# A change to a kernel

A Trainium2 kernel in Tile. Each change is traced through the code before it is run; then its result is given, and at the end why.

## The inputs

From the reference program:

~~~python
kernel_name = 'mk_conv_seq_d1_conv_nchw512_3e84c6'
def setup_inputs(seed: int = 0):
    np.random.seed(seed)
    _w = jnp.asarray
    def _rec_inputs():
        import jax
        import jax.numpy as jnp
        _gk = jax.random.key(seed)
        x = -0.0001732 + 1 * jax.random.normal(jax.random.fold_in(_gk, 1), (4, 512, 48, 48), jnp.float32)
        return x
    x = _rec_inputs()
    def _L0_conv_setup():
        import math
        import jax, jax.numpy as jnp
        import numpy as np
        EPS = 1e-05
        NUM_GROUPS = 32
        def _group_norm(x, scale, bias):
            b, c, h, w = x.shape
            xr = x.reshape(b, NUM_GROUPS, c // NUM_GROUPS, h, w)
            mean = xr.mean(axis=(2, 3, 4), keepdims=True)
            var = xr.var(axis=(2, 3, 4), keepdims=True)
            xn = ((xr - mean) * jax.lax.rsqrt(var + EPS)).reshape(b, c, h, w)
            return xn * scale[None, :, None, None] + bias[None, :, None, None]
        key = jax.random.key(seed)
        ks = jax.random.split(key, 4)
        B, C, H, W = (4, 512, 48, 48)
        return {'x': jax.random.normal(ks[0], (B, C, H, W), dtype=jnp.float32), 'gn_scale': jnp.ones((C,), dtype=jnp.float32), 'gn_bias': jnp.zeros((C,), dtype=jnp.float32), 'qkv_w': jax.random.normal(ks[1], (3 * C, C), dtype=jnp.float32) * (1.0 / math.sqrt(C)), 'qkv_b': jnp.zeros((3 * C,), dtype=jnp.float32), 'proj_w': jax.random.normal(ks[2], (C, C), dtype=jnp.float32) * (1.0 / math.sqrt(C)), 'proj_b': jnp.zeros((C,), dtype=jnp.float32), 'num_heads': 8}
    _L0_conv_all = _L0_conv_setup()
    _L0_conv_in = {k: v for k, v in _L0_conv_all.items() if k in ('gn_scale', 'gn_bias', 'qkv_w', 'qkv_b', 'proj_w', 'proj_b', )}
    del _L0_conv_all
    return {
        "x": x,
        "L0_conv_gn_scale": _L0_conv_in["gn_scale"],
        "L0_conv_gn_bias": _L0_conv_in["gn_bias"],
        "L0_conv_qkv_w": _L0_conv_in["qkv_w"],
        "L0_conv_qkv_b": _L0_conv_in["qkv_b"],
        "L0_conv_proj_w": _L0_conv_in["proj_w"],
        "L0_conv_proj_b": _L0_conv_in["proj_b"],
    }
~~~

## The kernel

This version passes the check below. Parts that the changes do not touch are left out, as marked.

~~~python
import math
from collections import deque
from contextlib import ExitStack
import numpy as np
import concourse.bass as bass
import concourse.tile as tile
from concourse import mybir
from concourse._compat import with_exitstack
from concourse.masks import make_identity
F32 = mybir.dt.float32
F32R = mybir.dt.float32r
F16 = mybir.dt.float16
I32 = mybir.dt.int32
AF = mybir.ActivationFunctionType
ALU = mybir.AluOpType
AX = mybir.AxisListType
PSUM = bass.MemoryType.PSUM
DRAM = bass.MemoryType.DRAM
B, C, T = 4, 512, 48 * 48
HEADS, D = 8, 64
GROUP = C // 32
EPS = 1e-5
P = 128
NC = C // P
NPAIR = HEADS // 2
NG = B * NPAIR
NT = T // P
SCALE = float(np.float16(1.0 / math.sqrt(math.sqrt(D))))
BURST = 3
BEHIND = 2
LAG = 2
GTB = 384
GNB = T // GTB
GTPB = GTB // P
QB = 512
QBLOCKS = [(o, min(QB, T - o)) for o in range(0, T, QB)]
NQ = len(QBLOCKS)
SUM_MIN, SUM_MAX = 256.0, 60000.0
IDLE = {"sync": 62, "scalar": 27, "gpsimd": 64, "tensor": 190}
# ... lines 40 to 51 left out
):
    nc = tc.nc
    const = ctx.enter_context(tc.tile_pool(name="const", bufs=1))
    xpool = ctx.enter_context(tc.tile_pool(name="xpool", bufs=2))
    blkp = ctx.enter_context(tc.tile_pool(name="blkp", bufs=2))
    apool = ctx.enter_context(tc.tile_pool(name="apool", bufs=5))
    ppool = ctx.enter_context(tc.tile_pool(name="ppool", bufs=4))
    work = ctx.enter_context(tc.tile_pool(name="work", bufs=2))
    ps_s = ctx.enter_context(tc.tile_pool(name="ps_s", bufs=2, space=PSUM))
    ps_av = ctx.enter_context(tc.tile_pool(name="ps_av", bufs=1, space=PSUM))
    ps_m = ctx.enter_context(tc.tile_pool(name="ps_m", bufs=2, space=PSUM))
    ps_w = ctx.enter_context(tc.tile_pool(name="ps_w", bufs=1, space=PSUM))
    def load_x(b):
        chunks = []
        for c in range(NC):
            t = xpool.tile([P, T], F32, tag=f"x{c}", name=f"x_{b}_{c}")
            for h in range(2):
                cols = bass.ts(h, T // 2)
                nc.sync.dma_start(t[:, cols], x[b, bass.ts(c, P), cols])
            chunks.append(t)
        return chunks
    xs = {0: load_x(0)}
    gsc = const.tile([P, NC], F32, name="gsc")
    gbi = const.tile([P, NC], F32, name="gbi")
    bqkv = const.tile([P, 3 * NC], F32, name="bqkv")
    bproj = const.tile([P, NC], F32, name="bproj")
    wqkv = const.tile([P, NC, 3 * C], F32, name="wqkv")
    wproj = const.tile([P, NC, C], F32, name="wproj")
# ... lines 80 to 83 left out
    for part in (1, 0, 2):
# ... lines 85 to 89 left out
    ident = const.tile([P, P], F16, name="ident")
    make_identity(nc, ident)
    gmat = const.tile([P, P // GROUP, GROUP], F32, name="gmat")
# ... lines 93 to 104 left out
    mhalf = const.tile([P, NC], F32, name="mhalf")
    nc.gpsimd.memset(mhalf, -0.5)
    bqk = const.tile([P, 2 * NC], F32, name="bqk")
    nc.vector.tensor_scalar(bqk, bqkv[:, : 2 * NC], SCALE, None, ALU.mult)
    kq = []
    for s in range(2):
        ke = const.tile([P, T], F16, name=f"ke{s}")
        ko = const.tile([P, T], F16, name=f"ko{s}")
        qe = const.tile([P, T], F16, name=f"qe{s}")
        qo = const.tile([P, T], F16, name=f"qo{s}")
        vv = const.tile([P, NT, 2, D + 1], F16, name=f"vv{s}")
# ... lines 116 to 121 left out
    sums = []
    for s in range(2):
        t = const.tile([P, GTB], F32, name=f"sums{s}")
# ... lines 125 to 127 left out
    def norm_items(b):
        mv = work.tile([P, NC, 2], F32, tag="mv", name=f"mv_{b}")
        items = []
        def chunk(c):
            st = work.tile([P, GNB, 6], F32, tag="st", name=f"st_{b}_{c}")
            for j in range(GNB):
                nc.vector.bn_stats(st[:, j, :], xs[b][c][:, bass.ts(j, GTB)])
            nc.vector.bn_aggr(mv[:, c, :], st.rearrange("p j s -> p (j s)"))
        def finish():
            pm = ps_w.tile([P, NC], F32, tag="pw", name=f"gmean_{b}")
            nc.tensor.matmul(pm, gmat2, mv[:, :, 0], start=True, stop=True)
            mean = work.tile([P, NC], F32, tag="gmean", name=f"mean_{b}")
            nc.vector.tensor_copy(mean, pm)
            dev = work.tile([P, NC], F32, tag="gdev", name=f"dev_{b}")
            nc.vector.tensor_tensor(dev, mv[:, :, 0], mean, ALU.subtract)
            dev2 = work.tile([P, NC], F32, tag="gdev2", name=f"dev2_{b}")
            nc.vector.tensor_tensor(dev2, dev, dev, ALU.mult)
            var = work.tile([P, NC], F32, tag="gvar", name=f"var_{b}")
            nc.vector.tensor_tensor(var, mv[:, :, 1], dev2, ALU.add)
            pv = ps_w.tile([P, NC], F32, tag="pw", name=f"gvar_{b}")
            nc.tensor.matmul(pv, gmat2, var, start=True, stop=True)
            veps = work.tile([P, NC], F32, tag="veps", name=f"veps_{b}")
            nc.vector.tensor_scalar(veps, pv, EPS, None, ALU.add)
            rstd = work.tile([P, NC], F32, tag="rstd", name=f"rstd_{b}")
            nc.gpsimd.tensor_tensor(rstd, veps, mhalf, ALU.pow)
            ga = work.tile([P, NC], F32, tag="ga", name=f"ga_{b}")
            nc.vector.tensor_tensor(ga, rstd, gsc, ALU.mult)
            mga = work.tile([P, NC], F32, tag="mga", name=f"mga_{b}")
            nc.vector.tensor_tensor(mga, mean, ga, ALU.mult)
            gb = work.tile([P, NC], F32, tag="gb", name=f"gb_{b}")
# ... lines 158 to 163 left out
    def pair_items(g):
        b, pr = divmod(g, NPAIR)
        ke, ko, qe, qo, vv = kq[g % 2]
        hn, pw = {}, {}
        items = []
        def load_hn(key, j):
            t = blkp.tile([P, NC, GTB], F32, tag="blk", name=f"hn_{g}_{key}")
# ... lines 171 to 181 left out
        def mm(part, key, c, name):
            if c == 0:
                pw[name] = ps_w.tile([P, GTB], F32, tag="pw", name=f"{name}_{g}")
            o = part * C + pr * P
            nc.tensor.matmul(
                pw[name],
                wqkv[:, c, o : o + P],
                hn[key][:, c, :],
                start=(c == 0),
                stop=(c == NC - 1),
            )
        def project(part, key, name, done):
            for c in range(NC):
                def one(c=c):
                    mm(part, key, c, name)
                    if c == NC - 1:
                        done(pw[name])
                items.append((0.64, one))
        def put_qk(part, j, even, odd):
            def done(ps):
                col = part * NPAIR + pr
                for lo, t in ((0, even), (D, odd)):
                    nc.scalar.activation(
                        t[lo : lo + D, bass.ts(j, GTB)],
                        ps[lo : lo + D, :],
                        AF.Identity,
                        bias=bqk[lo : lo + D, col : col + 1],
                        scale=SCALE,
                    )
            return done
        def put_v(j):
            def done(ps):
                vt = work.tile([P, GTB], F16, tag="vt", name=f"vt_{g}_{j}")
                col = 2 * NPAIR + pr
                nc.scalar.activation(vt, ps, AF.Identity, bias=bqkv[:, col : col + 1])
                pt = ps_w.tile([P, GTPB, 2, D], F16, tag="pw", name=f"vtr_{g}_{j}")
                for i in range(GTPB):
                    nc.tensor.transpose(
                        pt[:, i, :, :].rearrange("p h d -> p (h d)"),
                        vt[:, bass.ts(i, P)],
                        ident,
                    )
                nc.vector.tensor_copy(vv[:, bass.ts(j, GTPB), :, 0:D], pt)
            return done
        def max_tile(j, i, s, mx):
            t0 = (j * GTPB + i) * P
            for h, (q, k) in enumerate(((qe, ke), (qo, ko))):
                lo = h * D
                pm = ps_m.tile([P, GTB], F32, tag="pm", name=f"pm_{g}_{j}_{i}_{s}_{h}")
# ... lines 231 to 238 left out
        def put_max(j, mx):
            nm = work.tile([P, 2, GTPB], F32, tag="nm", name=f"nm_{g}_{j}")
            nc.vector.tensor_reduce(nm, mx, AX.X, ALU.max, negate=True)
            hl = work.tile([P, 2, GTPB, 2], F16, tag="hl", name=f"hl_{g}_{j}")
            nc.vector.tensor_copy(hl[:, :, :, 0], nm)
            nc.vector.tensor_tensor(hl[:, :, :, 1], nm, hl[:, :, :, 0], ALU.subtract)
            pt = ps_w.tile([P, GTB], F32, tag="pw", name=f"mt_{g}_{j}")
# ... lines 246 to 258 left out
        for j in range(GNB):
# ... lines 260 to 263 left out
            def new_mx(j=j, mx=mx):
                mx[0] = work.tile([P, 2, GTPB, GNB], F32, tag="mx", name=f"mx_{g}_{j}")
            items.append((0.0, new_mx))
            for i in range(GTPB):
                for s in range(GNB):
                    items.append(
                        (0.35, lambda j=j, i=i, s=s, mx=mx: max_tile(j, i, s, mx[0]))
                    )
            items.append((0.3, lambda j=j, mx=mx: put_max(j, mx[0])))
            items.append(("block", j))
        return items
    atts = {}
    def proj_items(b, j):
        cols = bass.ts(j, GTB)
        at, pw = {}, {}
        def load():
            at[0] = blkp.tile([P, NC, GTB], F32, tag="blk", name=f"a32_{b}_{j}")
            for c in range(NC):
                nc.gpsimd.tensor_copy(at[0][:, c, :], atts[b * NPAIR + c][:, cols])
        def one(o, c):
            if c == 0:
                pw[o] = ps_w.tile([P, GTB], F32, tag="pw", name=f"pr_{b}_{j}_{o}")
            nc.tensor.matmul(
                pw[o],
                wproj[:, c, bass.ts(o, P)],
                at[0][:, c, :],
                start=(c == 0),
                stop=(c == NC - 1),
            )
            if c == NC - 1:
                xt = xs[b][o][:, cols]
                nc.vector.scalar_tensor_tensor(
                    xt, pw[o], bproj[:, o : o + 1], xt, ALU.add, ALU.add
                )
                nc.sync.dma_start(out[b, bass.ts(o, P), cols], xt)
        items = [(0.0, load)]
        for o in range(NC):
            for c in range(NC):
                items.append((0.64, lambda o=o, c=c: one(o, c)))
        return items
    def attend(g, items):
        ke, ko, qe, qo, vv = kq[g % 2]
        heads = ((ke, qe, D + 2), (ko, qo, P))
        att = apool.tile([P, T], F16, tag="att", name=f"att_{g}")
        atts[g] = att
        steps = [(j, h, s) for j in range(GNB) for h in range(2) for s in range(NT // 2)]
        total = sum(w for w, _ in items) or 1.0
        done, nxt = 0.0, 0
        pt, av, avs = {}, {}, {}
        def scores(k):
            j, h, s = steps[k]
            kk, qq, rows = heads[h]
            ps = ps_s.tile([P, 2, 512], F32, tag="ps", name=f"ps_{g}_{k}")
            for i in range(2):
                nc.tensor.matmul(
                    ps[:, i, :GTB],
                    kk[0:rows, bass.ts(2 * s + i, P)],
                    qq[0:rows, bass.ts(j, GTB)],
                    start=True,
                    stop=True,
                )
            pt[k] = ppool.tile([P, 2, GTB], F16, tag="p", name=f"p_{g}_{k}")
            nc.scalar.activation(pt[k], ps[:, :, :GTB], AF.Exp)
        def values(k):
            j, h, s = steps[k]
            if s == 0:
                av[0] = ps_av.tile([D + 1, GTB], F32, tag="av", name=f"av_{g}_{j}_{h}")
            for i in range(2):
                nc.tensor.matmul(
                    av[0],
                    vv[:, 2 * s + i, h, :],
                    pt[k][:, i, :],
                    start=(s == 0 and i == 0),
                    stop=(s == NT // 2 - 1 and i == 1),
                )
            del pt[k]
            if s < NT // 2 - 1:
                return
            if h == 0:
                avs[j] = work.tile([P, GTB], F32, tag="avs", bufs=3, name=f"avs_{g}_{j}")
# ... lines 344 to 349 left out
            inv = work.tile([P, GTB], F32, tag="inv", name=f"inv_{g}_{j}")
            nc.vector.reciprocal(inv[0:97, :], sm[0:97, :])
            for jj in (j - 1, j):
                r = 64 * (jj % 2)
                ib = work.tile([P, GTB], F32, tag="ib", name=f"ib_{g}_{jj}")
# ... lines 355 to 358 left out
                )
        n = len(steps)
        for k in range(n + LAG):
            if k < n:
                scores(k)
            share = total * (k + 1) / (n - 4)
            while nxt < len(items) and done <= share:
                w, run = items[nxt]
                run()
                done += w
                nxt += 1
            if k >= LAG:
                values(k - LAG)
        while nxt < len(items):
            items[nxt][1]()
            nxt += 1
    def merged(items, at_block):
        found = []
        for it in items:
            if it[0] == "block":
                found += at_block(it[1])
            else:
                found.append(it)
        return found
    nothing = lambda j: []
    for _, run in norm_items(0) + merged(pair_items(0), nothing):
        run()
    last = B * NPAIR - 1
    for g in range(last + 1):
        b, pr = divmod(g, NPAIR)
        items = []
        if pr == 1 and b + 1 < B:
            xs[b + 1] = load_x(b + 1)
        if pr == 2 and b + 1 < B:
            items += norm_items(b + 1)
        if g < last:
            at_block = nothing
            if pr == 0 and b > 0:
# ... lines 397 to 415 left out
):
    nc = tc.nc
    RES = NC
    const = ctx.enter_context(tc.tile_pool(name="const", bufs=1))
    xpool = ctx.enter_context(tc.tile_pool(name="xpool", bufs=1))
    qkp = ctx.enter_context(tc.tile_pool(name="qkp", bufs=3))
    vpool = ctx.enter_context(tc.tile_pool(name="vpool", bufs=1))
    apool = ctx.enter_context(tc.tile_pool(name="apool", bufs=2 * NPAIR - 1))
    ppool = ctx.enter_context(tc.tile_pool(name="ppool", bufs=3))
    work = ctx.enter_context(tc.tile_pool(name="work", bufs=2))
    small = ctx.enter_context(tc.tile_pool(name="small", bufs=2))
    dram = ctx.enter_context(tc.tile_pool(name="dram", bufs=4, space=DRAM))
    ps_s = ctx.enter_context(tc.tile_pool(name="ps_s", bufs=3, space=PSUM))
    ps_av = ctx.enter_context(tc.tile_pool(name="ps_av", bufs=1, space=PSUM))
    ps_w = ctx.enter_context(tc.tile_pool(name="ps_w", bufs=1, space=PSUM))
    hn = {}
    SPARE = {(1, 2): lambda c: ("res", RES), (1, 3): lambda c: (f"a32_{c}", 1)}
    def load_x(b, j, c, engine):
        o, n = QBLOCKS[j]
        name = f"x_{b}_{c}_{j}"
        if (b, j) in SPARE:
            tag, bufs = SPARE[b, j](c)
            t = work.tile([P, n], F32, tag=tag, bufs=bufs, name=name)
        else:
            t = xpool.tile([P, n], F32, tag=f"x{c}_{j}", name=name)
        engine.dma_start(t, x[b, bass.ts(c, P), o : o + n])
        hn[b, c, j] = t
    def load_block(b, j):
        for c in range(NC):
            load_x(b, j, c, nc.sync)
    gsc = const.tile([P, NC], F32, name="gsc")
    gbi = const.tile([P, NC], F32, name="gbi")
    bqkv = const.tile([P, 3 * NC], F32, name="bqkv")
    bproj = const.tile([P, NC], F32, name="bproj")
    wqkv = const.tile([P, NC, 3 * C], F32, name="wqkv")
# ... lines 451 to 453 left out
    nc.gpsimd.dma_start(bproj, proj_b)
    def load_w(part, cols, engine):
        cols = slice(part * C + cols.start, part * C + cols.stop)
        engine.dma_start(
            wqkv[:, :, cols], qkv_wT[:, cols].rearrange("(c p) o -> p c o", p=P)
        )
    for c in range(NC):
        for j in range(NQ):
            load_x(0, j, c, nc.scalar if c == 0 and j % 2 else nc.sync)
        if c == 0:
            load_w(1, slice(0, P), nc.scalar)
            load_w(0, slice(0, P), nc.scalar)
    load_w(1, slice(P, C), nc.sync)
    load_w(0, slice(P, C), nc.sync)
    load_w(2, slice(0, C), nc.sync)
    bv = const.tile([P, C], F32, name="bv")
    brow = dram.tile([1, C], F32, tag="brow", bufs=1, name="brow")
    nc.sync.dma_start(
        brow.rearrange("a (n p) -> a n p", p=P),
        qkv_b[:, 2 * NC :].rearrange("p n -> n p").unsqueeze(0),
    )
    nc.sync.dma_start(bv, brow.to_broadcast((P, C)))
    whi = const.tile([P, NC, C], F32R, name="whi")
    wlo = const.tile([P, NC, C], F32R, name="wlo")
    wproj = {}
    def load_wproj(c):
        wproj[c] = work.tile([P, C], F32, tag="res", bufs=RES, name=f"wproj_{c}")
        nc.sync.dma_start(wproj[c], proj_wT[bass.ts(c, P), :])
    def split_wproj(c):
        w = wproj.pop(c)
        nc.vector.tensor_copy(whi[:, c, :], w)
        nc.vector.tensor_tensor(
            wlo[:, c, :], w, whi[:, c, :].bitcast(F32), ALU.subtract
        )
    mhalf = const.tile([P, 2], F32, name="mhalf")
    nc.gpsimd.memset(mhalf, -0.5)
    ones = const.tile([P, 1], F32, name="ones")
    nc.gpsimd.memset(ones, 1.0)
    ones16 = const.tile([P, D], F16, name="ones16")
    nc.gpsimd.memset(ones16, 1.0)
    share = const.tile([P, P // GROUP, GROUP], F32, name="share")
# ... lines 495 to 505 left out
    fine = const.tile([P, 2 * QB // P], F32, name="fine")
    nc.gpsimd.memset(fine, 1.0)
    alone = [True]
    def chain_bank(name):
        if alone[0]:
            return ps_s.tile([P, 2, QB], F32, tag="ps", name=name)[:, 0, :]
        return ps_w.tile([P, QB], F32, tag="pw", name=name)
    def small_bank(name):
        return ps_w.tile([P, QB], F32, tag="pw", name=name)
    stat, coef, ab = {}, {}, {}
    ALL = range(NC)
    SQ = 32
    NGROUP = SQ // GROUP
    moments = const.tile([P, 3, SQ], F32, name="moments")
    nc.gpsimd.memset(moments, 1.0)
    def stats(b, j, c):
        if b not in stat:
            stat[b] = small.tile([P, NC, NQ, 6], F32, tag="st", bufs=1, name=f"st_{b}")
        nc.vector.bn_stats(stat[b][:, c, j, :], hn[b, c, j])
    def aggregate(b, chunks=ALL):
        for c in chunks:
            nc.vector.bn_aggr(
                moments[:, 1:, c], stat[b][:, c].rearrange("p j s -> p (j s)")
            )
    def small_tile(n, tag):
        return small.tile([P, n], F32, tag=tag, bufs=1, name=tag)
    def group_scale(b, chunks=ALL):
# ... lines 533 to 539 left out
        veps = small_tile(NGROUP, "veps")
        nc.vector.tensor_scalar(veps, grouped[:, :, 1], EPS, None, ALU.add)
        rstd = small_tile(NGROUP, "rstd")
        nc.gpsimd.tensor_tensor(rstd, veps, mhalf, ALU.pow)
        both = small_tile(SQ * 2, "both").rearrange("p (s c) -> p s c", s=2)
        spread = both.rearrange("p s (g j) -> p s g j", g=NGROUP)
        nc.vector.tensor_copy(
            spread[:, 0], grouped[:, :, 0:1].to_broadcast((P, NGROUP, GROUP))
        )
        coef[b, chunks[0]] = both, spread, rstd
    def coefficients(b, chunks=ALL):
        both, spread, rstd = coef.pop((b, chunks[0]))
        nc.vector.tensor_copy(
            spread[:, 1], rstd.unsqueeze(2).to_broadcast((P, NGROUP, GROUP))
        )
        cols = small_tile(SQ * 2, "cols").rearrange("p (s c) -> p s c", s=2)
        nc.vector.transpose(cols, both)
        cs = slice(chunks[0], chunks[-1] + 1)
        ga, mga, gb = (
            small.tile([P, NC], F32, tag=f"{n}{chunks[0] % 2}", name=f"{n}_{b}")[:, cs]
# ... lines 560 to 566 left out
    def scale_bias(c, tag, col, mg):
        ga, gb = (small_tile(1, f"{n}_{tag}") for n in ("ga", "gb"))
        nc.vector.tensor_tensor(ga, col, gsc[:, c : c + 1], ALU.mult)
        nc.vector.tensor_scalar(gb, col, mg, gbi[:, c : c + 1], ALU.mult, ALU.add)
        ab[0, c] = ga, gb
    def shifted(c, tag, mean):
        mg = small_tile(1, f"mg_{tag}")
        nc.vector.scalar_tensor_tensor(
            mg, mean, -1.0, gsc[:, c : c + 1], ALU.mult, ALU.mult
        )
        return mg
    def by_scalar(t, scale, bias):
        nc.scalar.activation(t, t, AF.Identity, bias=bias, scale=scale)
    def by_vector(t, scale, bias):
        nc.vector.tensor_scalar(t, t, scale, bias, ALU.mult, ALU.add)
    def first_group(meanwhile):
        c = 0
# ... lines 584 to 586 left out
        pv = ps_s.tile([P, 2, QB], F32, tag="ps", name="first_vars")[:, 0, 0:1]
        dev, dev2, veps, rstd = (
            small_tile(1, f"first_{n}") for n in ("dev", "dev2", "veps", "rstd")
        )
        nc.tensor.matmul(pm, by, mean, start=True, stop=True)
        nc.tensor.matmul(pv, by, var, start=True, stop=False)
        nc.vector.tensor_tensor(dev, mean, pm, ALU.subtract)
        nc.vector.tensor_tensor(dev2, dev, dev, ALU.mult)
        nc.tensor.matmul(pv, by, dev2, start=False, stop=True)
        mg = shifted(c, "a", pm)
        small_first, then = hn[0, c, NQ - 1], hn[0, c, 0]
        by_scalar(small_first, gsc[:, c : c + 1], mg)
        by_scalar(then, gsc[:, c : c + 1], mg)
        nc.vector.tensor_scalar(veps, pv, EPS, None, ALU.add)
        nc.gpsimd.tensor_tensor(rstd, veps, mhalf[:, 0:1], ALU.pow)
        meanwhile()
# ... lines 603 to 605 left out
        for j in range(1, NQ - 1):
            by_scalar(hn[0, c, j], *ab[0, c])
    def next_group(c):
        tag = "ab"[c % 2]
        def by_group(t):
            return t.rearrange("p (g j) -> p g j", g=NGROUP)
        def to_channels(t):
            return t.unsqueeze(2).to_broadcast((P, NGROUP, GROUP))
        aggregate(0, (c,))
        turned = small_tile(SQ * 3, "turned")
# ... lines 616 to 619 left out
        veps, rstd = small_tile(NGROUP, "veps"), small_tile(NGROUP, "rstd")
        nc.vector.tensor_scalar(veps, grouped[:, :, 1], EPS, None, ALU.add)
        nc.gpsimd.tensor_tensor(rstd, veps, mhalf, ALU.pow)
        means, mean_cols = small_tile(SQ, "means"), small_tile(SQ, "mean_cols")
        nc.vector.tensor_copy(by_group(means), to_channels(grouped[:, :, 0]))
        nc.vector.transpose(mean_cols, means)
        mg = shifted(c, tag, mean_cols[:, c : c + 1])
        first = hn[0, c, NQ - 1]
        by_scalar(first, gsc[:, c : c + 1], mg)
        scales, cols = small_tile(SQ, "scales"), small_tile(SQ, "cols")
        nc.vector.tensor_copy(by_group(scales), to_channels(rstd))
        nc.vector.transpose(cols, scales)
        by_scalar(first, cols[:, c : c + 1], gbi[:, c : c + 1])
        scale_bias(c, tag, cols[:, c : c + 1], mg)
        for j in range(NQ - 1):
            by_scalar(hn[0, c, j], *ab[0, c])
    def norm(b, j, c):
        t = hn[b, c, j]
        ga, gb = ab[b, c]
        nc.vector.tensor_scalar(t, t, ga, gb, ALU.mult, ALU.add)
    def piece(us, run, first=False, last=False, when=None):
        return [us, run, first, last, when, 0, NG]
    def chain_pieces(us, one, steps):
        def run(chunks):
            for c in chunks:
                one(c)
        return [
            piece(us * len(chunks), lambda chunks=chunks: run(chunks), i == 0, last)
            for i, chunks in enumerate(steps)
            for last in (i == len(steps) - 1,)
        ]
    idle_left = dict(IDLE)
    def idle_once(*engines):
        for engine in engines:
            if idle_left[engine] > 0:
                idle_left[engine] -= 1
                getattr(nc, engine).nop("place", nofuse=True)
    HALVES = (range(NC // 2), range(NC // 2, NC))
    WHOLE = (range(NC),)
    qk = {}
    def qk_steps(g, part, j, bank=None):
# ... lines 661 to 663 left out
        def one(c):
            if g not in qk:
                qk[g] = [
                    qkp.tile([P, T], F16, tag=a, name=f"{a}_{g}") for a in ("q", "k")
                ]
            if c == 0 and bank is None:
                pw[0] = chain_bank(f"pqk_{g}_{part}_{j}")
            w0 = part * C + pr * P
            for lo in (0, D):
                nc.tensor.matmul(
                    pw[0][lo : lo + D, :n],
                    wqkv[:, c, w0 + lo : w0 + lo + D],
                    hn[b, c, j],
                    start=(c == 0),
                    stop=(c == NC - 1),
                )
                idle_once("tensor")
            def evacuate():
                col = part * NPAIR + pr
                nc.vector.tensor_scalar(
                    qk[g][part][:, o : o + n],
                    pw[0][:, :n],
                    bqkv[:, col : col + 1],
                    SCALE,
                    ALU.add,
                    ALU.mult,
                )
            if bank is not None:
                return evacuate
            if c == NC - 1:
                evacuate()
        return one
    def qk_chain(g, part, j):
        n = QBLOCKS[j][1]
        steps = qk_steps(g, part, j)
        return chain_pieces(n / 600.0, steps, HALVES if n == QB else WHOLE)
    vv = {}
    def v_chain(b, half, i):
        cols = bass.ts(half, C // 2)
        pw = {}
        def one(a):
            if a == 0:
                if i == 0:
                    vv[b, half] = vpool.tile(
                        [P, NT, C // 2], F16, tag=f"v{half}", name=f"v{half}_{b}"
                    )
                pw[0] = chain_bank(f"pv_{b}_{half}_{i}").rearrange(
                    "p (a n) -> p a n", a=2
                )
            at = (i + a) * P % QB
            for c in range(NC):
                for lo in (0, D):
                    nc.tensor.matmul(
                        pw[0][lo : lo + D, a, :],
                        hn[b, c, i * P // QB][:, at + lo : at + lo + D],
                        wqkv[:, c, 2 * C + half * C // 2 :][:, : C // 2],
                        start=(c == 0),
                        stop=(c == NC - 1),
                    )
            if a == 1:
                nc.vector.tensor_tensor(
                    vv[b, half][:, i : i + 2, :],
                    pw[0],
                    bv[:, cols].unsqueeze(1).to_broadcast((P, 2, C // 2)),
                    ALU.add,
                )
        return chain_pieces(1.72, one, (range(1), range(1, 2)))
# ... lines 731 to 740 left out
    def rows_of(dram_tensor, b, j, chunks):
        o, n = QBLOCKS[j]
        found = dram_tensor[b, chunks[0] * P : (chunks[-1] + 1) * P, o : o + n]
        return found.rearrange("(m p) n -> p m n", p=P)
    def residual(b, j, chunks):
        n = QBLOCKS[j][1]
        if in_two(b, j):
            tag = f"x{chunks[0]}_{(j - NQ + 2) % 3}"
            xt = xpool.tile([P, QB], F32, tag=tag, name=f"r_{b}_{j}_{chunks[0]}")
        else:
            xt = work.tile(
                [P, QB], F32, tag="res", bufs=RES, name=f"r_{b}_{j}_{chunks[0]}"
            )
        xt = xt.rearrange("p (m n) -> p m n", n=n)
        nc.sync.dma_start(xt, rows_of(x, b, j, chunks))
        res[b, j, chunks[0]] = xt
    def in_two(b, j):
        return b == B - 1 and j >= NQ - 3
    def left_over(b, j):
        return b == B - 1 and j >= NQ - 2
    divided = [-1]
    def beside_exps():
        return range(NC - 1 if divided[0] == now[0] else NC // 2, NC)
    EARLY = range(2)
    def att32(b, j, pairs=range(NC), beside=None):
        o, n = QBLOCKS[j]
        for c in pairs:
            if left_over(b, j):
                t = xpool.tile([P, n], F32R, tag=f"x{c}_{j}", name=f"a32_{b}_{j}_{c}")
            elif in_two(b, j) and c in EARLY:
                t = xpool.tile(
                    [P, n], F32R, tag=f"x{2 * c + 1}_1", name=f"a32_{b}_{j}_{c}"
                )
            else:
                t = work.tile(
# ... lines 776 to 781 left out
            else:
                nc.scalar.copy(at32[b, j, c], source)
    def proj_chain(b, j, m, ps, pairs=range(NC)):
        n = QBLOCKS[j][1]
        steps = [(c, w) for c in pairs for w in (whi, wlo)]
        for i, (c, w) in enumerate(steps):
            nc.tensor.matmul(
                ps[:, :n],
                w[:, c, bass.ts(m, P)],
                at32[b, j, c],
                start=(i == 0),
                stop=(i == len(steps) - 1),
            )
    FIRST, LAST = range(NC - 1), range(NC - 1, NC)
    def proj_run(b, j, chunks, pairs=range(NC), bank=None):
        n = QBLOCKS[j][1]
        if bank is None:
            bank = chain_bank(f"pr_{b}_{j}_{chunks[0]}")
        places = [bank[:, i * n : (i + 1) * n] for i in range(len(chunks))]
        for m, ps in zip(chunks, places):
            proj_chain(b, j, m, ps, pairs)
        xt = res[b, j, chunks[0]]
        def evacuate():
            if pairs == LAST:
                ps = bank[:, : len(chunks) * n].rearrange("p (m n) -> p m n", n=n)
                nc.vector.tensor_tensor(xt, ps, xt, ALU.add)
            else:
                for i, m in enumerate(chunks):
                    bias = bproj[:, m : m + 1]
                    nc.vector.scalar_tensor_tensor(
                        xt[:, i], places[i], bias, xt[:, i], ALU.add, ALU.add
                    )
        def store(engine=nc.sync):
            engine.dma_start(rows_of(out, b, j, chunks), xt)
        return evacuate, store
    def proj_piece(b, j, chunks, pairs=range(NC), ahead=None):
        def run():
            evacuate, store = proj_run(b, j, chunks, pairs)
            evacuate()
            if pairs == LAST:
                finished.add((j, chunks[0]))
            if pairs != FIRST:
                loads.append((now[0] + 1, store))
            if ahead is not None:
                loads.append((now[0] + 1, ahead))
        return piece(QB / 290.0 * len(pairs) / NC, run, True, True)
    def proj_pieces(b, j):
        def ahead(k):
            if k < len(proj_list) and not in_two(b, proj_list[k][0]):
                residual(b, *proj_list[k])
        def begin():
            if in_two(b, j):
                att32(b, j, LAST)
            elif (b, j) == (B - 1, 0):
                att32(b, j, range(len(EARLY), NC))
            else:
                att32(b, j)
            if j == 0:
                ahead(0)
                ahead(1)
# ... lines 842 to 848 left out
    nothing = const.tile([1, 1], I32, name="nothing")
    nc.gpsimd.memset(nothing, 0)
    def expect_end(*engines):
        taken = nc.values_load(
            nothing[0:1, 0:1],
            engines=engines,
            min_val=0,
            max_val=1,
            skip_runtime_bounds_check_because="it is a constant",
        )
        tc.mark_branch_hint_location("fallback", taken, engines)
    open_sums = set()
    av, acc, pts, avx, sums, rowd, ibs = {}, {}, {}, {}, {}, {}, {}
    stream = []
    for g in range(NG):
        for j, (o, n) in enumerate(QBLOCKS):
            count = NT * n // QB // BURST
            stream += [(g, j, k, k == count - 1) for k in range(count)]
    per_pair = len(stream) // NG
    per_batch = per_pair * NPAIR
    def scores(u, ahead_of_last=None):
        g, j, k, _ = u
        o, n = QBLOCKS[j]
        per = QB // n
        qt, kt = qk[g]
        pt = ppool.tile([P, BURST, 2, QB], F16, tag="p", name=f"p_{g}_{j}_{k}")
        for r in range(BURST):
            if r == BURST - 1 and ahead_of_last:
                ahead_of_last()
            ps = ps_s.tile([P, 2, QB], F32, tag="ps", name=f"ps_{g}_{j}_{k}_{r}")
            for a in range(per):
                i = (k * BURST + r) * per + a
                for h in range(2):
                    rows = slice(h * D, (h + 1) * D)
                    nc.tensor.matmul(
                        ps[:, h, a * n : (a + 1) * n],
                        kt[rows, bass.ts(i, P)],
                        qt[rows, o : o + n],
                        start=True,
                        stop=True,
                    )
            nc.scalar.activation(pt[:, r], ps, AF.Exp)
        pts[u] = pt
    def values(u):
        g, j, k, last = u
        b, pr = divmod(g, NPAIR)
        o, n = QBLOCKS[j]
        per = QB // n
        pt = pts.pop(u)
        if k == 0:
            if j == 0:
                atts[g] = apool.tile([P, T], F16, tag="att", name=f"att_{g}")
            av[0] = ps_av.tile([P, QB], F32, tag="av", name=f"av_{g}_{j}")
        for r in range(BURST):
            for a in range(per):
                i = (k * BURST + r) * per + a
                for h in range(2):
                    lo = h * D
                    nc.tensor.matmul(
                        av[0][lo : lo + D, :n],
                        vv[b, pr // 2][:, i, pr % 2 * P + lo : pr % 2 * P + lo + D],
                        pt[:, r, h, a * n : (a + 1) * n],
                        start=(i == 0),
                        stop=(i == NT - 1),
                    )
        if last and u is not stream[-1]:
            avx[g, j] = work.tile([P, QB], F32, tag="avx", name=f"avx_{g}_{j}")
            nc.vector.tensor_copy(avx[g, j][:, :n], av[0][:, :n])
    joins = deque()
    def add(u):
        g, j, k, last = u
        pt = pts[u]
        if k == 0:
            acc[g, j] = [pt]
            return
        if j >= NQ - 2 and g == NG - 1 and (last or j == NQ - 1):
            acc[g, j].append(pt)
            return
        before = acc[g, j][0]
        if k == 1:
            acc[g, j] = [
                work.tile(
                    [P, BURST, 2, QB], F16, tag="acc", bufs=1, name=f"acc_{g}_{j}"
                )
            ]
        t = acc[g, j][0]
        nc.vector.tensor_tensor(t, before, pt, ALU.add)
        if last:
            acc[g, j] = [t[:, :1]]
            def join(r):
                nc.vector.tensor_tensor(t[:, 0], t[:, 0], t[:, r], ALU.add)
            for r in range(1, BURST - 1):
                join(r)
            joins.append(lambda: join(BURST - 1))
    def add_up(g, j, bank=None, more=False):
        o, n = QBLOCKS[j]
        per = QB // n
        sl = bank
        if bank is None:
            sl = ps_av.tile([P, QB], F32, tag="av", name=f"sl_{g}_{j}")
# ... lines 949 to 954 left out
        for i, (t, r, a) in enumerate(steps):
            for h in range(2):
                lo = h * D
                nc.tensor.matmul(
                    sl[lo : lo + D, :n],
                    ones16,
                    t[:, r, h, a * n : (a + 1) * n],
                    start=(i == 0 and (g, j) not in open_sums),
                    stop=(i == len(steps) - 1 and not more),
                )
        if more:
            acc[g, j] = []
            open_sums.add((g, j))
        return sl
    def rows(g, j, sl):
        o, n = QBLOCKS[j]
        sx = work.tile([P, QB], F32, tag="rows", name=f"slx_{g}_{j}")
        nc.vector.tensor_copy(sx[:, :n], sl[:, :n])
        sm = small.tile([P, 2, QB // P], F32, tag="sums", name=f"sums_{g}_{j}")
        for h in range(2):
            nc.sync.dma_start(sm[:, h, : n // P], sx[h * D : h * D + 1, :n])
        sums[g, j] = sm
        return sx
    def divide_here(g, j, source, products, engine):
        o, n = QBLOCKS[j]
        inv = work.tile([P, QB], F32, tag="rows", name=f"inv_{g}_{j}")
        nc.vector.reciprocal(inv[:, :n], source[:, :n])
        engine.tensor_tensor(
            atts[g][:, o : o + n], products[:, :n], inv[:, :n], ALU.mult
        )
    def check_sums(g, j):
        n = QBLOCKS[j][1]
        sm = sums[g, j][:, :, : n // P]
        ok = fine.rearrange("p (h i) -> p h i", h=2)[:, :, : n // P]
        for op, limit in ((ALU.is_ge, SUM_MIN), (ALU.is_le, SUM_MAX)):
            t = small.tile([P, 2, QB // P], F32, tag="in", name=f"in_{g}_{j}")
            t = t[:, :, : n // P]
            nc.gpsimd.tensor_scalar(t, sm, limit, None, op)
            nc.gpsimd.tensor_tensor(ok, ok, t, ALU.mult)
    def invert(g, j):
        n = QBLOCKS[j][1]
        per = n // P
        inv = small.tile([P, 2, QB // P], F32, tag="inv", name=f"inv_{g}_{j}")
        nc.vector.reciprocal(inv[:, :, :per], sums[g, j][:, :, :per])
        row = dram.tile([2, QB], F32, tag="row", name=f"row_{g}_{j}")
        nc.sync.dma_start(
            row[:, :n].rearrange("h (p i) -> p h i", i=per), inv[:, :, :per]
        )
        rowd[g, j] = row
    def spread(g, j):
        n = QBLOCKS[j][1]
        row = rowd.pop((g, j))
        ib = work.tile([P, QB], F32, tag="rows", name=f"ib_{g}_{j}")
        for h in range(2):
            nc.sync.dma_start(
                ib[h * D : (h + 1) * D, :n], row[h : h + 1, :n].to_broadcast((D, n))
            )
        ibs[g, j] = ib
    def divide(g, j):
        divided[0] = now[0]
        o, n = QBLOCKS[j]
        nc.gpsimd.tensor_tensor(
            atts[g][:, o : o + n],
            avx.pop((g, j))[:, :n],
            ibs.pop((g, j))[:, :n],
            ALU.mult,
        )
    beside = []
    def put(pieces, after=0, need=NG):
        for p in pieces:
            p[5], p[6] = after, need
        beside.extend(pieces)
    def put_run(run, *args, when=None, after=0):
        put([piece(0.05, lambda: run(*args), when=when)], after)
    def reload(b, j):
        def run():
            load_block(b, j)
            n = now[0] + 3
            for c in range(NC):
                tasks.append((n, 0.65, lambda c=c: stats(b, j, c)))
            if j == NQ - 1:
                tasks.append((n, 0.65, lambda: aggregate(b)))
                power = lambda: group_scale(b)
                powers.add(power)
                tasks.append((n, 1.2, power))
                tasks.append((n, 0.9, lambda: coefficients(b)))
                for jj in range(NQ):
                    for c in range(NC):
                        run = lambda jj=jj, c=c: normalize(b, jj, c)
                        tasks.append((n, 0.55, run))
        loads.append((now[0] + 1, run))
    def normalize(b, j, c):
        norm(b, j, c)
        normed[b, j, c] = now[0]
    def do_tasks(room):
        while tasks and tasks[0][0] <= now[0] and room > 0:
            if tasks[0][2] in powers and copies_next():
                break
            _, us, run = tasks.popleft()
            run()
            room -= us
    powers = set()
    def copies_next():
        return any(p[0] == 0.0 and p[5] <= now[0] for p in beside[:2])
    def put_qk(g, part, blocks=range(NQ)):
        for j in blocks:
            put(qk_chain(g, part, j), (g - 2) * per_pair - 1, g)
    def put_v(b, half, tiles=range(0, NT, 2)):
        for i in tiles:
            g = b * NPAIR + 2 * half
            pieces = v_chain(b, half, i)
            last = (b, i * P // QB, NC - 1)
            if half == 0:
                pieces[0][4] = lambda last=last: normed.get(last, now[0]) < now[0]
            put(pieces, (g - 2) * per_pair + 1, g)
    ends = [i for i, u in enumerate(stream) if u[3]]
    projs = {(b, j): proj_pieces(b, j) for b in range(B) for j in range(NQ)}
    def ready(b, j):
        if b < B - 1:
            return BEHIND + 6
        return BEHIND + (4 if j == NQ - 3 else 5)
    def put_convert(b, j):
        end = ends[((b + 1) * NPAIR - 1) * NQ + j]
        put(projs[b, j][0], end + ready(b, j))
    def put_proj(b, j, ahead=None):
        end = ends[((b + 1) * NPAIR - 1) * NQ + j]
        for p in projs[b, j][1]:
            if ahead:
                put_run(*ahead.pop(0))
            put([p], end + ready(b, j) + 1)
    def put_first(b, j, ahead):
        for jj, chunks in proj_list:
            if jj == j:
                if ahead:
                    put_run(*ahead.pop(0))
                put([proj_piece(b, j, chunks, FIRST)])
    for b in range(B):
# ... lines 1092 to 1107 left out
        tiles = {j: range(o // P, (o + n) // P, 2) for j, (o, n) in enumerate(QBLOCKS)}
        for j in early:
            put_v(b, 1, tiles[j])
        if b == B - 1:
# ... lines 1112 to 1115 left out
            THIRD = range(len(EARLY), NC - 1)
# ... lines 1117 to 1124 left out
            ]
            ahead.append((att32, b, NQ - 2, THIRD))
            for j in range(NQ):
                put_proj(old, j, ahead)
# ... lines 1129 to 1161 left out
            put_proj(old, NQ - 1)
        put_qk(g + 4, 1)
        put_qk(g + 4, 0)
        put_qk(g + 5, 1)
        put_qk(g + 5, 0)
    busy = ppool.tile([P, 2, QB], F16, tag="p", name="busy")
    nc.vector.memset(busy[:, 0, :], 1.0)
    def keep_busy(count, idle):
        for _ in range(count):
            nc.tensor.matmul(
                idle, busy[:, 0, :P], busy[:, 0, :], start=True, stop=True
            )
    keep_busy(16, ps_av.tile([P, QB], F32, tag="av", name="idle"))
    for j in range(NQ):
        stats(0, j, 0)
    aggregate(0, (0,))
    def meanwhile():
        keep_busy(4, ps_av.tile([P, QB], F32, tag="av", name="idle_again"))
        stats(0, 0, 1)
    first_group(meanwhile)
    eight = [(1, j) for j in (NQ - 1, *range(NQ - 1))] + [(0, j) for j in range(8 - NQ)]
    banks = [
        t[:, i, :]
        for k in range(3)
        for t in (ps_s.tile([P, 2, QB], F32, tag="ps", name=f"ps_{k}"),)
        for i in range(2)
    ]
    banks.append(ps_av.tile([P, QB], F32, tag="av", name="first_av"))
    banks.append(small_bank("first_w"))
    chains = [qk_steps(0, *a, bank) for a, bank in zip(eight, banks)]
    for c in range(NC):
        if c + 1 < NC:
            for j in range(NQ):
                if (j, c) != (0, 0):
                    stats(0, j, c + 1)
            next_group(c + 1)
        for i, chain in enumerate(chains):
            evacuate = chain(c)
            if c == NC - 1 and i % 2 == 1:
                before()
                evacuate()
            before = evacuate
    for j in range(8 - NQ, NQ):
        for p in qk_chain(0, 0, j):
            p[1]()
    for i in range(0, NT, 2):
        for p in v_chain(0, 0, i):
            p[1]()
    alone[0] = False
    credit = [0.0]
    kinds = mybir.EngineType
    def issue():
        us, run = beside.pop(0)[:2]
        run()
        credit[0] -= us
    def fill(n):
        idle = beside and beside[0][4] and not beside[0][4]()
        if ended(n - 1):
            room = 1.1 if idle else 0.0
        elif ended(n - BEHIND - 1) or ended(n - BEHIND - 2):
            room = 1.1 if idle else 0.5
        else:
            room = 2.4 if idle else 1.1
        do_tasks(room)
        rate, work = 0.0, 0.0
        for us, _, _, _, _, _, need in beside:
            work += us
            left = min(need * per_pair, len(stream) - 4) - n
            rate = max(rate, work / max(left, 1))
        credit[0] = min(credit[0] + rate, 4.0)
        closed = False
        while beside:
            us, _, first, last, when, after, _ = beside[0]
            if after > n or (first and closed) or (when and not when()):
                break
            if us > 0.1 and credit[0] < (0.0 if first and last else us / 2):
                break
            issue()
            closed = closed or last
    def wanted(g):
        while any(p[6] <= g for p in beside):
            while loads:
                loads.popleft()[1]()
            while tasks:
                tasks.popleft()[2]()
            issue()
            credit[0] = max(credit[0], 0.0)
    ended = lambda n: 0 <= n < len(stream) and stream[n][3]
    end = len(stream)
    soon = ends[-3:-1]
    def block_at(n):
        return stream[n][:2] if ended(n) and n not in soon else None
    def load_due(n):
        while loads and loads[0][0] <= n:
            loads.popleft()[1]()
    for n in range(end):
# ... lines 1258 to 1263 left out
        inside = n - BEHIND == soon[1]
        scores(stream[n], (lambda: values(stream[n - BEHIND])) if inside else None)
        if summed:
            rows(*summed, add_up(*summed))
            load_due(n)
        if inside:
            expect_end(kinds.DVE)
        if n > 0:
            add(stream[n - 1])
        filled = summed or n - BEHIND - 1 in soon
        if filled:
# ... lines 1275 to 1288 left out
        if n - BEHIND in soon:
            g, j = stream[n - BEHIND][:2]
            sx = rows(g, j, add_up(g, j))
            if n - BEHIND == soon[1]:
                divide_here(g, j, sx, avx[g, j], nc.gpsimd)
# ... lines 1294 to 1306 left out
    def last_banks(name):
        return ps_s.tile([P, 2, QB], F32, tag="ps", name=name)
# ... lines 1309 to 1312 left out
    add_up(g, j, sl, more=True)
    add(stream[-1])
    expect_end(kinds.PE)
    values(stream[-1])
    add_up(g, j, sl)
    ahead, todo = todo[: len(beside)], todo[len(beside) :]
    assert len(todo) == NC + 2 and len(ahead) in (1, 2)
    def last_run(k, bank=None):
        return proj_run(b, *k, LAST, bank)
    def beyond(k, name, tag):
        bank = chain_bank(name)
        _, store = last_run(k, bank)
        t = xpool.tile([P, QB], F32, tag=tag, name=f"beyond_{name}")
        xt = res[b, k[0], k[1][0]].rearrange("p m n -> p (m n)")
        def copy():
            nc.scalar.copy(t, bank)
        def finish():
            nc.gpsimd.tensor_tensor(xt, t, xt, ALU.add)
            return store
        return copy, finish
    expect_end(kinds.SP)
    inv = work.tile([P, QB], F32, tag="rows", name=f"inv_{g}_{j}")[:, :n]
# ... lines 1335 to 1342 left out
    for i, k in enumerate(todo[:NC]):
        if i % 2 == 0:
            banks = last_banks(f"rest_{i}")
        ends_of.append(last_run(k, banks[:, i % 2, :]))
    expect_end(kinds.Activation)
    att32(b, j, LAST)
    if len(ahead) > 1:
        copy, later = beyond(ahead[1], "ahead_1", "x1_3")
        copy()
    every = fine.shape[1] + n
    fines = work.tile([P, QB], F32, tag="rows", name="fines")[:, :every]
    nc.gpsimd.tensor_scalar(fines[:, :n], inv, 1.0 / SUM_MAX, None, ALU.is_ge)
    ok = work.tile([P, QB], F32, tag="avx", name="ok")[:, :n]
    nc.gpsimd.tensor_scalar(ok, inv, 1.0 / SUM_MIN, None, ALU.is_le)
    nc.gpsimd.tensor_tensor(fines[:, :n], fines[:, :n], ok, ALU.mult)
    nc.gpsimd.tensor_copy(fines[:, n:], fine)
    if len(ahead) > 1:
        store_ahead = later()
    last_av = ps_av.tile([P, QB], F32, tag="av", name="last_av")
    for k, bank in zip(todo[NC:], (held[:, 1, :], last_av)):
        ends_of.append(last_run(k, bank))
    good = small.tile([P, 1], F32, tag="good", bufs=1, name="good")
    pf = small_bank("count")[:1, :1]
    for i, (evacuate, store) in enumerate(ends_of):
        evacuate()
        store(nc.scalar if i % 2 else nc.sync)
        if i == NC:
            nc.vector.tensor_reduce(good, fines, AX.X, ALU.add)
            nc.tensor.matmul(pf, good, ones, start=True, stop=True)
    if len(ahead) > 1:
        store_ahead()
    nc.vector.tensor_scalar(flag, pf, P * every - 0.5, None, ALU.is_lt)
@with_exitstack
def group_norm_attention(ctx: ExitStack, tc: tile.TileContext, *args):
    nc = tc.nc
    keep = ctx.enter_context(tc.tile_pool(name="keep", bufs=1))
    flag = keep.tile([1, 1], I32, name="flag")
# ... lines 1380 to 1399 left out
):
    import concourse.bacc as bacc
    from concourse.bass_utils import run_bass_kernel_spmd
    def columns(v):
        return np.ascontiguousarray(np.asarray(v).reshape(-1, P).T)
# ... lines 1405 to 1414 left out
    args = [
        nc.dram_tensor(n, a.shape, mybir.dt.from_np(a.dtype), kind="ExternalInput").ap()
        for n, a in arrays.items()
    ]
    out = nc.dram_tensor("out_dram", (B, C, T), F32, kind="ExternalOutput").ap()
# ... lines 1420 to 1424 left out
~~~

## The check

Each version is built for the chip and then run in the instruction-level simulator with its race detector on. The run must end, and the outputs must be finite and agree with the reference within bounds. A version can fail by a data race, a semaphore race, a deadlock, NaN or inf, wrong values, a read of memory that it has not written, or a refusal by the build. The simulator fills memory that was never written with NaN and refuses most reads of bytes that still belong to an earlier tile. Tile gives a tile its slot at its first write; tiles of one tag take their slots in the order in which the code first writes them, while other ready work may be reordered; a deadlock over slots is found when the kernel is built.

## Change 1, to the kernel above

~~~diff
--- before.py
+++ after.py
@@ -1204,7 +1204,47 @@
     for j in range(8 - NQ, NQ):
         for p in qk_chain(0, 0, j):
             p[1]()
-    for i in range(0, NT, 2):
+    def v_row(half_bank, b, half, i, part, first, last):
+        rows = slice(part * D, (part + 1) * D)
+        bankv = half_bank.rearrange("p (a n) -> p a n", a=2)
+        out = []
+        for a in range(2):
+            at = (i + a) * P % QB
+            for c in range(NC):
+                out.append((bankv[:, a, :], hn[b, c, i * P // QB][rows, at : at + P],
+                    wqkv[rows, c, 2 * C + half * C // 2 :][:, : C // 2],
+                    first and a == 0 and c == 0, last and a == 1 and c == NC - 1))
+        return out
+    for i in range(0, NT - 2, 4):
+        slot = ps_s.tile([P, 2, QB], F32, tag="ps", name=f"vp_{i}")
+        if i == 0:
+            vv[0, 0] = vpool.tile([P, NT, C // 2], F16, tag="v0", name="v0_0")
+        prev = None
+        for step in range(2):
+            la = v_row(slot[:, 0, :], 0, 0, i, step, step == 0, step == 1)
+            lb = v_row(slot[:, 1, :], 0, 0, i + 2, 1 - step, step == 0, step == 1)
+            got = []
+            for xa, xb in zip(la, lb):
+                for o_, w_, m_, st, sp in (xa, xb):
+                    if step == 1 and len(got) == 0:
+                        pass
+                    mm = nc.tensor.matmul(o_, w_, m_, start=st, stop=sp)
+                    got.append(mm)
+            if step == 0:
+                for mm in got[-2:]:
+                    pass
+                nc.tensor.drain()
+                firsts = None
+            elif 0:
+                pass
+        for q in range(2):
+            nc.vector.tensor_tensor(
+                    vv[0, 0][:, i + 2 * q : i + 2 * q + 2, :],
+                    slot[:, q, :].rearrange("p (a n) -> p a n", a=2),
+                    bv[:, 0 : C // 2].unsqueeze(1).to_broadcast((P, 2, C // 2)),
+                    ALU.add,
+                )
+    for i in range(NT - 2, NT, 2):
         for p in v_chain(0, 0, i):
             p[1]()
     alone[0] = False
~~~

### Trace

1. The diff has one hunk, placed after the `qk_chain(0, 0, j)` loop of the second kernel body.
- It adds `v_row`, which lists 8 matmuls with a contraction of 64 rows, writing all 128 partitions of one PSUM bank.
- It adds a loop `i in range(0, NT - 2, 4)` that takes a tile `vp_{i}` of tag `"ps"` from `ps_s` (bufs=3, shape [128, 2, 512] fp32) and creates `vv[0, 0]` at `i == 0`.
- It emits two steps of 16 interleaved matmuls, with `nc.tensor.drain()` after step 0, then two `nc.vector.tensor_tensor` evacuations.
- `v_chain(0, 0, i)` now runs only for `i = 16`.

2. Coverage. `NT = 2304 / 128 = 18`, so `i` takes 0, 4, 8, 12. Bank 0 computes tiles i, i+1 and bank 1 tiles i+2, i+3. The evacuations write `vv[0, 0][:, i+2q : i+2q+2, :]`, so tiles 0 to 15 are written. The tail `range(16, 18, 2)` writes tiles 16 and 17. There `if i == 0` is false, so it uses the `vv[0, 0]` that the new loop created with the same tag `v0` and shape [128, 18, 256]. All 18 tiles have a writer before `values` reads them.

3. Operands. For `la` at i=0, `at` is 0 and 128 in block 0; for `lb` (i=2) it is 256 and 384 in block 0. At i=12: `12*128 // 512 = 3`, `at` 0 and 128; `lb` with 14 gives block 3, `at` 256 and 384, ending at column 512. All lie inside the [128, 512] tiles `hn[0, c, j]`. The stationary operand is [64, 128], the moving operand `wqkv[rows, c, 1024:1280]` is [64, 256], both fp32 and both starting at partition 0 or 64. The output `bankv[:, a, :]` is [128, 256] fp32, 1 KiB inside one 2 KiB bank, starting at partition 0. The Trainium skill, "TensorE: Matmul & The Clock Gate", ties the row position to the operands' start partition, at 0/32/64/96; 0 and 64 are legal. The part of `wqkv` read is filled by `load_w(2, slice(0, C), nc.sync)`.

4. The sum. Bank 0 takes rows 0:64 in step 0 and rows 64:128 in step 1; bank 1 takes them in the opposite order through `1 - step`. Each output gets 4 chunks × 2 halves, which is all 512 channels once.

5. Written-bits. Does `a = 1` lose or inherit anything without its own start? `start` is true only for `first and a == 0 and c == 0`. In bank 0, step 0:
- a=0, c=0: start clears the bits of the whole bank on all four quadrants (M=128), then writes columns 0:256.
- a=0, c=1..3: bits set, accumulate.
- a=1, c=0: columns 256:512 have clear bits, so it overwrites.
- a=1, c=1..3: accumulate.
Step 1 has no start, so both column ranges keep accumulating. The Trainium skill, "PSUM — Partial Sum Buffer", gives this idiom: one start per bank and quadrant, with groups on disjoint columns. The start of `lb` clears only bank 1. The simulator follows the bits, so the values come out right when the writes land in order.

6. Neighbours on TensorE inside a step. The traced order is A0, B0, A1, B1, … A7, B7. In step 0 every A is row tile 0 into bank 0 and every B is row tile 64 into bank 1. Two different row tiles run side by side but never into the same bank. The scheduler cannot mix steps within a bank, because each matmul rewrites the region or follows earlier writers of that bank.

7. The step boundary. Do two row tiles write one bank at the same time? The last writer of bank 0 in step 0 is A7 (row tile 0); the first writer in step 1 is row tile 64. Bank 1 changes from row tile 64 to row tile 0. The same PSUM page quotes that different row tiles may not access one bank at once, that software must synchronise them, and that such pairs were measured to raise the collision error. Matmuls start and complete in program order, but that allows overlap: A0 of step 1 can start while B7, and A7 before it, are in flight. Tile gives two TensorE instructions queue order only, which does not cover row tiles, and both banks belong to the one tile `slot`.

8. Does `nc.tensor.drain()` close it? A drain waits for the engine to go idle, so it separates the pair only if it sits in the queue between A7/B7 of step 0 and A0/B0 of step 1. The call has no operands, reads and writes no tile, and its result is dropped. The loops `for mm in got[-2:]: pass`, `if step == 1 and len(got) == 0: pass` and `elif 0: pass` add no edge. Tile draws dependencies from tile accesses and may reorder ready work, so the drain is ready from the start, while the matmuls must wait for normalised `hn`, for `wqkv` and for a `"ps"` slot. TensorE stalls on such waits earlier in the prologue, for example in `first_group` and the chains over `c`, and a ready instruction can be placed there. All four drains can therefore leave their place, and no printed line pins them or puts a semaphore between the steps.

9. First meeting. At i=0 the pair is A7 of step 0 (bank 0, columns 256:512, row tile 0) and A0 of step 1 (bank 0, columns 0:256, row tile 64), all four quadrants; disjoint columns do not help, since the conflict is by bank and quadrant. The same pair recurs at i=4, 8, 12 and in bank 1.

10. Between trips. Bank reuse goes through the slots of `"ps"`: `vp_12` takes a slot only after the release of an earlier tile, which follows its two VectorE reads, so a cross-engine wait stands between the old and new writers. The evacuations read a bank after all 16 of its writers, ordered by Tile. Each has one PSUM input and the SBUF broadcast of `bv[:, 0:256]`, writing fp16 to SBUF, which is legal.

11. Slots and space. Each `vp_{i}` is written and read within its trip, and no later tile of the tag is needed to free it, so no cycle arises. Tile shapes equal those already under `"ps"` and `v0`; nothing grows.

12. Weighing. Coverage, indices, bits and slots close. The open fault is the change of row tile within one bank at the step boundary, guarded only by a drain that no dependency holds in place. A pass needs the drain to stay in traced position and to be honoured as ordering; a refusal of the drain under Tile is less likely and is not shown by the printed lines. The forecast is a PSUM bank conflict between TensorE writes, first at `vp_0`.

Verdict before the run: it fails with a data race (chance of passing: 33 in 100).

### Result

The version passed the check.

## Why change 1 passed

A near version failed with a data race:

~~~text
PsumBankConflict: PSUM bank conflict (core 0): PE WRITE(vp_0_513) and the earlier PE WRITE(vp_0_513) both use PSUM bank 0, partitions 0-31, and nothing orders them: the earlier instruction is PE instruction #138 and engine PE is only synchronized with PE instructions through #103. PSUM collision: two Tensor Engine matmuls from different row tiles (stationary operands at SBUF partitions 0 and 64, tiling mode 64x128) write the same PSUM bank quadrant (partitions 0-127 and 0-127) without ordering. The PE array runs different row tiles of one tiling mode concurrently; on trn2 this is NRT error 1004 (PSUM_COLLISION) at 4 or more fp32 columns per matmul and silently wrong sums at 1-2 columns.
[cut]
~~~

From that version to this one:

~~~diff
--- before.py
+++ after.py
@@ -1216,5 +1216,4 @@
                     first and a == 0 and c == 0, last and a == 1 and c == NC - 1))
         return out
-    MODE = 1
     for i in range(0, NT - 2, 4):
         slot = ps_s.tile([P, 2, QB], F32, tag="ps", name=f"vp_{i}")
@@ -1228,9 +1227,14 @@
             for xa, xb in zip(la, lb):
                 for o_, w_, m_, st, sp in (xa, xb):
-                    got.append(nc.tensor.matmul(o_, w_, m_, start=st, stop=sp))
+                    if step == 1 and len(got) == 0:
+                        pass
+                    mm = nc.tensor.matmul(o_, w_, m_, start=st, stop=sp)
+                    got.append(mm)
             if step == 0:
-                prev = got[-2:]
+                for mm in got[-2:]:
+                    pass
+                nc.tensor.drain()
                 firsts = None
-            elif MODE:
+            elif 0:
                 pass
         for q in range(2):
~~~

The risk lies at the step boundary. `slot[:, 0, :]` is written from rows 0:64 in step 0 and from rows 64:128 in step 1, and `slot[:, 1, :]` the other way round through `1 - step`. The Trainium skill, "PSUM — Partial Sum Buffer", states that different row tiles must not write one bank at once and that software must order them. The message states the same rule, and the two agree. `nc.tensor.drain()` under `if step == 0` supplies the order: by that page a drain waits until the engine is fully idle.

The drain is the only instruction that this diff adds; the rest is `pass` and bookkeeping. Without it, the run reports two PE writes of `vp_0_513` to PSUM bank 0 from partitions 0 and 64, with #138 unordered because PE was synchronized only through #103. The pair is likely a step 0 and a step 1 matmul of `la` at `i = 0`.

The earlier kernel needed no drain here. `v_chain` contracts all 128 rows and splits only the output partitions by `lo`. The `scores` that takes `u` sends each row half to its own bank, `ps[:, h, ...]`.

The emitted position of the drain is not printed. On the chip: not run.

The trace in hindsight. Step 8 went wrong: "All four drains can therefore leave their place". It assumed that Tile hoists an instruction without operands ahead of stalled matmuls. The check's text says only that other ready work may be reordered; no printed line shows that this drain is moved past the matmuls around it, so the verdict rested on a guess. The printed code showed the drain on `nc.tensor`, after the 16 matmuls of step 0 and before the 16 of step 1, exactly at the hazard that steps 7 and 9 had located. Step 12 named this condition for a pass and still ranked it below the race.

Step 9 describes the version without the drain, not this one. Step 6, "The scheduler cannot mix steps within a bank", agrees with the queue order that step 7 gives two TensorE instructions on one bank. It granted the matmuls a traced order that step 8 denied the drain. The counts in steps 2 to 5 and 10 hold on recount, and no second fault was named.

To carry over. When a change makes matmuls of different row tiles of one tiling mode write the same PSUM bank quadrant in turn, check that something orders them at each switch of row tile. A `nc.tensor.drain()` traced between the two groups served here, where `tc.manual_schedule` keeps each engine's instructions in the order written; without that, check that the scheduler does not move it.
